# A change to a kernel

A Trainium2 kernel in raw Bass. Each change is traced through the code before it is run; then its result is given, and at the end why.

## The inputs

From the reference program:

~~~python
kernel_name = 'mk_prb_d1_jaxref_r4_551a56'
~~~

The reference program's inputs, by name, type and shape:

~~~text
L0_attn_x: float32 [8, 1024, 512]
L0_attn_Wq: float32 [256, 512]
L0_attn_Wk: float32 [256, 512]
L0_attn_Wv: float32 [512, 512]
L0_attn_Wog: float32 [512, 512]
L0_attn_Wig: float32 [8, 512]
L0_attn_big: float32 [8]
L0_attn_Wfg: float32 [8, 512]
L0_attn_bfg: float32 [8]
L0_attn_gamma: float32 [8, 64]
L0_attn_Wout: float32 [512, 512]
L0_ffn_w_gate: float32 [2048, 512]
L0_ffn_w_up: float32 [2048, 512]
L0_ffn_w_down: float32 [512, 2048]
~~~

## The kernel

This version passes the check below. Parts that the changes do not touch are left out, as marked.

~~~python
from contextlib import ExitStack
import concourse.bass as bass
from concourse import mybir
ALU = mybir.AluOpType
ACT = mybir.ActivationFunctionType
AX = mybir.AxisListType
F32 = mybir.dt.float32
F32R = mybir.dt.float32r
F16 = mybir.dt.float16
BF16 = mybir.dt.bfloat16
I32 = mybir.dt.int32
R_MAX = bass.bass_isa.ReduceOp.max
P = 128
D = 512
KC = D // P
BATCH, SEQ = 8, 1024
BLOCK = 256
NCH = BLOCK // P
NB = BATCH * SEQ // BLOCK
PER_SEQ = SEQ // BLOCK
NH, DQ, DV = 8, 32, 64
NG = 2
HG = NH // NG
VW = DV + 2
GW = HG * VW
HID = 2048
NJ = HID // P
GR = 40
NU = 2 * NH * DQ
XS = 2.0 ** 8
# ... lines 31 to 37 stand in the diff
         "ffn6", "st0", "ffn7", "ffn8", "st1", "ffn9", "ffn10", "st2", "ffn11", "hoT0", "ffn12", "st3", "o1",
         "ffn13", "att0", "ffn14", "ffn15", "xT0", "xT1", "hoT1", "att1"])
NUSE = len(USES)
# ... lines 41 to 44 left out
def uses_told(b, before=NUSE):
    return sum(n in TELLS for n in USES[b:before:3])
# ... lines 47 to 58 left out
AFTER[13] = ["att0", "scale1"]
AFTER[14] = ["heads1"]
AFTER[15] = ["xT0", "xT1", "hoT1"]
# ... lines 62 to 73 stand in the diff
    def step(self, ins):
        self.k += 1
        ins.then_inc(self.sem, 1)
    def settle(self, eng, i):
        eng.wait_ge(self.sem, i * self.per + self.k)
    def close(self):
        assert self.k == self.per, (self.k, self.per)
def mlstm_mlp_kernel(nc, x, w_dram, gate_bias, gamma, out):
    ctx = ExitStack()
    with ctx:
        def sb(name, shape, dt):
            return ctx.enter_context(nc.sbuf_tensor(name, shape, dt))
        def pb(name):
            return ctx.enter_context(nc.psum_tensor(name, [P, 512], F32))
        def sem(name):
            return ctx.enter_context(nc.semaphore(name))
        wt = {n: sb(f"parts_{n}", [P, 2, c], F16) for n, c in WCOLS.items()}
# ... lines 91 to 93 left out
        w_o = wt["o"][:, :, :].rearrange("p h (k f) -> p h k f", k=KC)
        w_g = wt["g"][:, :, :].rearrange("p h (k f) -> p h k f", k=KC)
        w_u = wt["u"][:, :, :].rearrange("p h (k f) -> p h k f", k=KC)
# ... lines 97 to 105 stand in the diff
        keep = sb("keep", [P, NB + 1], F32)
        amax = sb("amax", [P, NS], F32)
# ... lines 108 to 165 stand in the diff
        hsum, mu, den, rden, vsum, var, rd, fac = (small[:, 24 + 8 * n:32 + 8 * n] for n in range(8))
        m_carry = small[0:NH, 96:97]
        decay = small[:, 100:100 + NG * NCH].rearrange("p (g c) -> p g c", g=NG)
# ... lines 169 to 175 stand in the diff
        w_scaled = sem("w_scaled")
        w_hi = sem("w_hi")
        w_split = sem("w_split")
        w_unscaled = sem("w_unscaled")
        consts = sem("consts")
        dve_set = sem("dve_set")
        pool_set = sem("pool_set")
        ready_set = sem("ready_set")
        first_xt = sem("first_xt")
        x_loaded = sem("x_loaded")
# ... lines 186 to 190 left out
        stats_ready = sem("stats_ready")
        factors_ready = sem("factors_ready")
        xn_ready = sem("xn_ready")
        xt_hi = sem("xt_hi")
        xt_ready = sem("xt_ready")
        log_f_ready = sem("log_f_ready")
        rows_ready = sem("rows_ready")
        we_ready = sem("we_ready")
        parts_ready = sem("parts_ready")
        pair_ready = sem("pair_ready")
        e_full = sem("e_full")
# ... lines 202 to 208 stand in the diff
        state_ready = sem("state_ready")
        centered = sem("centered")
        squared = sem("squared")
# ... lines 212 to 221 left out
        dve_own = sem("dve_own")
        pool_own = sem("pool_own")
        def bank(name):
            return work[bank_no(name)]
        def free_of(name):
            return work_free[bank_no(name)]
        def wait_bank(eng, i, name):
            n, b = USES.index(name), bank_no(name)
            eng.wait_ge(work_free[b], START + i * uses_told(b) + uses_told(b, n))
            if n >= 3 and USES[n - 3].startswith("xT"):
                eng.wait_ge(xt_ready, NCH * (i + 1) + int(USES[n - 3][-1]) + 1)
        def wait_full(eng, i, name):
            eng.wait_ge(work_full, i * NUSE + USES.index(name) + 1)
        def wait_drained(eng, i, name):
            b = bank_no(name)
            eng.wait_ge(work_free[b], START + i * uses_told(b) + uses_told(b, USES.index(name)) + 1)
        block = ctx.enter_context(nc.Block())
        x_blocks = x.rearrange("(i c p) d -> i p c d", c=NCH, p=P)
        out_blocks = out.rearrange("(i c p) d -> i p c d", c=NCH, p=P)
        @block.sync
# ... lines 242 to 256 stand in the diff
                sp.wait_ge(res_done, START + NCH * (i + 1))
                sp.dma_start(out_blocks[bass.ds(i, 1), :, :, :], res).then_inc(out_stored, 16)
            sp.wait_ge(x_loaded, 16 * (NB + 1))
            sp.wait_ge(out_stored, START + 16 * NB)
        @block.gpsimd
        def _(pool):
            g = nc.gpsimd
            own_k = [0]
            def link(ins):
# ... lines 266 to 282 stand in the diff
                                     pattern=[[-1, NH]], channel_multiplier=1))
            link(g.memset(pair_r[:, :, :].bitcast(F32), 0.0))
            for first in (64, 96):
                link(g.affine_select(out=pair_r[:, :, :], in_=pair_r[:, :, :].bitcast(F32),
                                     compare_op=ALU.not_equal, fill=1.0, base=-first,
                                     pattern=[[-1, NH], [0, P]], channel_multiplier=1))
# ... lines 289 to 297 left out
            link(g.memset(keep[:, 0:NB + 1:PER_SEQ], 0.0))
            link(g.memset(ln_eps[:, :], LN_EPS))
            link(g.memset(xs[:, :], XS))
# ... lines 301 to 339 stand in the diff
                                    diag[0:GR, :].unsqueeze(2).broadcast_to((GR, NH, P)),
                                    ALU.mult).then_inc(pair_ready, 1)
                pool.wait_ge(parts_ready, i + 1)
                pair(0)
                for j in range(NJ):
                    pool.wait_ge(h_hi, i * NJ + j + 1)
# ... lines 346 to 351 stand in the diff
                        if step.startswith("scale"):
                            pool.wait_ge(var_ready, i * NCH + int(step[-1]) + 1)
                            g.tensor_tensor(rd, var, half_pow[:, :], ALU.pow).then_inc(rd_ready, 1)
                        if step == "mean_var":
                            pool.wait_ge(stats_ready, NCH * (i + 2))
                            norm_factors(i, own)
                own.close()
# ... lines 359 to 373 stand in the diff
            def norm_x(i):
                act.wait_ge(factors_ready, i + 1)
# ... lines 376 to 387 stand in the diff
                s.activation(tg[0:GR, :], bank("gates")[0:GR, 0:BLOCK], ACT.Tanh, bias=bias[:, 0:1],
                             scale=unscale[0:GR, 0:1]).then_inc(free_of("gates"), 1)
                wait_drained(act, i, "gates")
                own.step(s.activation(lf[0:NH, :], tg[32:32 + NH, :], ACT.Exp, scale=-CAP))
                own.settle(act, i)
                s.activation(lf[0:NH, :], lf[0:NH, :], ACT.Ln, bias=1.0).then_inc(log_f_ready, 1)
                wait_full(act, i, "q")
                s.activation(at["qs"], bank("q")[:, :], ACT.Copy,
                             scale=unscale[:, NS:NS + 1]).then_inc(free_of("q"), 1)
# ... lines 397 to 402 stand in the diff
                                 scale=unscale[:, sc["v"]:sc["v"] + 1]).then_inc(free_of(f"v{c}"), 1)
                act.wait_ge(out_stored, START + 16 * i)
                act.wait_ge(x_loaded, 16 * (i + 1))
                for c in range(NCH):
                    s.activation(res[:, c, :], xin[:, c, :], ACT.Copy).then_inc(res_copied, 1)
                for j in range(NJ):
# ... lines 409 to 411 left out
                    s.activation(tt[:, j % 2, :], bank(f"ffn{j}")[:, 0:BLOCK], ACT.Tanh,
                                 scale=unscale[:, sc["g"]:sc["g"] + 1]).then_inc(tanh_done, 1)
                    wait_drained(act, i, f"ffn{j}")
                    s.activation(hh[:, j % HB, 0, :], tt[:, j % 2, :], ACT.Copy).then_inc(h_hi, 1)
                    if j == 2:
                        act.wait_ge(rows_ready, i + 1)
                        s.activation(we[0:72, :], wr[0:72, :], ACT.Exp).then_inc(we_ready, 1)
                    for step in AFTER[j]:
                        k = int(step[-1]) if step[-1].isdigit() else 0
                        if step == "wT":
                            wait_full(act, i, "wT")
                            s.activation(at["wtok"], bank("wT")[:, 0:NCH * 72], ACT.Copy).then_inc(free_of("wT"), 1)
                        elif step.startswith("es"):
# ... lines 425 to 427 left out
                            s.activation(pm[:, k % 2, :], e_bank[:, :], ACT.Exp).then_inc(exp_done, 1)
                        elif step in ("o0", "o1"):
                            wait_full(act, i, step)
                            act.wait_ge(ho_ready, START + i * NCH + k)
                            s.activation(to, bank(step)[:, :], ACT.Tanh,
                                         scale=unscale[:, sc["o"]:sc["o"] + 1]).then_inc(free_of(step), 1)
                        elif step.startswith("pv"):
                            act.wait_ge(pv_full, i * 4 + k + 1)
                            act.wait_ge(ho_ready, START + i * NCH + k // 2)
                            s.activation(num[:, HG * (k % 2):HG * (k % 2) + HG, :],
                                         o_bank[:, 0:GW].rearrange("p (h e) -> p h e", h=HG),
                                         ACT.Copy).then_inc(num_ready, 1)
                        elif step.startswith("center"):
                            act.wait_ge(centered, i * NCH + k + 1)
                            s.activation(sq, num[:, :, 0:DV], ACT.Square).then_inc(squared, 1)
                        elif step.startswith("hoT"):
                            wait_full(act, i, step)
                            s.activation(ho[:, 0, :, :], bank(step)[:, :].rearrange("p (k t) -> p k t", k=KC),
                                         ACT.Copy).then_inc(ho_hi, 1)
                        elif step == "xn":
                            act.wait_ge(xt_ready, NCH * (i + 1))
# ... lines 449 to 454 left out
        def _(dve):
            d = nc.vector
            k = [0]
            def link(ins):
                k[0] += 1
# ... lines 460 to 481 stand in the diff
                                     ALU.bitwise_and))
# ... lines 483 to 502 stand in the diff
                link(d.tensor_scalar(unscale[:, sc[name]:sc[name] + 1], pow2[:, sc[name]:sc[name] + 1], f, None,
                                     ALU.mult))
            link(d.tensor_scalar(unscale[:, NS:NS + 1], unscale[:, sc["qk"]:sc["qk"] + 1], float(DQ) ** -0.5, None,
                                 ALU.mult))
            link(d.tensor_tensor(unscale[:, NS + 1:NS + 2], pow2[:, sc["g"]:sc["g"] + 1],
                                 pow2[:, sc["u"]:sc["u"] + 1], ALU.mult))
# ... lines 509 to 535 stand in the diff
                d.scalar_tensor_tensor(out=res[:, c, :], in0=bank(f"att{c}")[:, :],
                                       scalar=unscale[:, sc["out"]:sc["out"] + 1], in1=res[:, c, :],
                                       op0=ALU.mult, op1=ALU.add).then_inc(free_of(f"att{c}"), 1)
            with dve.Fori(0, NB) as i:
                own = Count(dve_own, DVE_OWN)
                dve.wait_ge(log_f_ready, i + 1)
                own.step(d.tensor_scalar(lf[0:NH, :], lf[0:NH, :], -1.0, None, ALU.mult))
                own.step(d.tensor_scalar(ip[0:NH, :], tg[0:NH, :], CAP, None, ALU.mult))
                own.settle(dve, i)
                own.step(d.tensor_tensor_scan(bc[0:NH, :], restart[:, :], lf[0:NH, :], 0.0, ALU.mult, ALU.add))
                own.step(d.tensor_tensor_scan(mm[0:NH, :], lf[0:NH, :], ip[0:NH, :], m_carry, ALU.add, ALU.max))
                own.settle(dve, i)
                own.step(d.tensor_tensor(uu[0:NH, :], mm[0:NH, :], bc[0:NH, :], ALU.subtract))
                own.step(d.tensor_tensor(aa[0:NH, :], ip[0:NH, :], bc[0:NH, :], ALU.subtract))
                own.settle(dve, i)
                for c in range(NCH):
                    span, end = slice(c * P, (c + 1) * P), c * P + P - 1
                    prev = m_carry if c == 0 else mm[0:NH, c * P - 1:c * P]
                    own.step(d.tensor_scalar(wr[0:NH, span], uu[0:NH, span], prev, -1.0, ALU.subtract, ALU.mult))
                    own.step(d.tensor_scalar(wr[32:32 + NH, span], aa[0:NH, span], uu[0:NH, end:end + 1], None,
                                             ALU.subtract))
                d.tensor_scalar(wr[64:64 + NH, :], mm[0:NH, :], -1.0, None, ALU.mult).then_inc(rows_ready, 1)
# ... lines 558 to 560 left out
                own.settle(dve, i)
                own.step(d.tensor_scalar(m_carry, mm[0:NH, BLOCK - 1:BLOCK], keep[0:NH, bass.ds(i + 1, 1)], None,
                                         ALU.mult))
# ... lines 564 to 573 stand in the diff
                    own.step(d.scalar_tensor_tensor(out=tt[:, j % 2, :], in0=tt[:, j % 2, :], scalar=1.0,
                                                    in1=b[:, 0:BLOCK], op0=ALU.add, op1=ALU.mult))
                    own.settle(dve, i)
                    d.scalar_tensor_tensor(out=tt[:, j % 2, :], in0=tt[:, j % 2, :], scalar=HS,
                                           in1=b[:, BLOCK:2 * BLOCK], op0=ALU.mult,
                                           op1=ALU.mult).then_inc(free_of(f"ffn{j}"), 1)
                    for step in AFTER[j]:
# ... lines 581 to 587 stand in the diff
                            wb = bank("wbc")[:, :].rearrange("p (g t) -> p g t", g=NG)
                            wait_full(dve, i, "wbc")
                            wait_drained(dve, i, "q")
                            d.tensor_tensor(at["qi"], at["qs"], bank("wbc")[:, :], ALU.mult).then_inc(qi_ready, 1)
                            d.tensor_copy(decay, wb[:, :, P - 1:BLOCK:P]).then_inc(free_of("wbc"), 1)
                        elif step == "kT":
                            wait_full(dve, i, "kT")
                            wait_drained(dve, i, "wT")
                            d.tensor_tensor(kt[:, :, :].rearrange("p c (h e) -> p c h e", h=NH),
                                            bank("kT")[:, :].rearrange("p (c h e) -> p c h e", c=NCH, h=NH),
# ... lines 598 to 607 stand in the diff
                            wait_drained(dve, i, "wbc")
                            d.tensor_tensor(upd, own_head[:, :], bank(f"st{k_}")[:, 0:GW],
                                            ALU.mult).then_inc(free_of(f"st{k_}"), 1)
                            wait_drained(dve, i, f"st{k_}")
                            d.scalar_tensor_tensor(out=state[:, g, :], in0=state[:, g, :],
                                                   scalar=decay[:, g, c:c + 1], in1=upd, op0=ALU.mult,
                                                   op1=ALU.add).then_inc(state_ready, 1)
                            if k_ == 3:
                                dve.wait_ge(state_ready, START + i * 5 + 4)
                                d.tensor_scalar(at["state"], at["state"], keep[:, bass.ds(i + 1, 1)], None,
                                                ALU.mult).then_inc(state_ready, 1)
                        elif step.startswith("center"):
                            dve.wait_ge(num_ready, START + i * 4 + 2 * k_ + 2)
# ... lines 621 to 624 left out
                            d.tensor_tensor(num[:, :, 0:DV], num[:, :, 0:DV],
                                            mu.unsqueeze(2).broadcast_to((P, NH, DV)),
                                            ALU.subtract).then_inc(centered, 1)
# ... lines 628 to 635 left out
                        elif step.startswith("scale"):
                            dve.wait_ge(squared, i * NCH + k_ + 1)
# ... lines 638 to 673 left out
        def _(pe):
            t = nc.tensor
            def three(dst, w, a, first, last):
                t.matmul(dst, w[0], a[0], start=first, stop=False, skip_group_check=True)
                t.matmul(dst, w[0], a[1], start=False, stop=False, skip_group_check=True)
                return t.matmul(dst, w[1], a[0], start=False, stop=last, skip_group_check=True)
            def by_feature(dst, w, f0, f1):
                for k in range(KC):
                    mm_ = three(dst, (w[:, 0, k, f0:f1], w[:, 1, k, f0:f1]), (xt[:, k, 0, :], xt[:, k, 1, :]),
                                k == 0, k == KC - 1)
                return mm_
            def by_token(dst, c, w):
                span = slice(c * P, (c + 1) * P)
                for k in range(KC):
                    mm_ = three(dst, (xt[:, k, 0, span], xt[:, k, 1, span]), (w[:, 0, k, :], w[:, 1, k, :]),
# ... lines 689 to 697 left out
            with pe.Fori(0, NB) as i:
                def down(j):
                    pe.wait_ge(h_ready, i * NJ + j + 1)
                    for c in range(NCH):
                        if j == 0:
                            pe.wait_ge(res_done, START + i * NCH)
                        span = slice(c * P, (c + 1) * P)
                        h = hh[:, j % HB, :, :]
                        mm_ = three(acc[c][:, :], (h[:, 0, span], h[:, 1, span]), (w_d[:, 0, j, :], w_d[:, 1, j, :]),
                                    j == 0, j == NJ - 1)
                        if j == NJ - 1:
                            mm_.then_inc(acc_full, 1)
                def project(c):
                    wait_drained(pe, i, f"hoT{c}")
                    for n in range(KC):
                        mm_ = three(bank(f"att{c}")[:, :], (ho[:, 0, n, :], ho[:, 1, n, :]),
                                    (w_out[:, 0, n, :], w_out[:, 1, n, :]), n == 0, n == KC - 1)
                    mm_.then_inc(work_full, 1)
                pe.wait_ge(xt_ready, NCH * (i + 1))
                wait_bank(pe, i, "gates")
                by_feature(bank("gates")[0:GR, 0:BLOCK], w_gates, 0, GR).then_inc(work_full, 1)
                for name, f in (("q", 0), ("k", NH * DQ)):
                    wait_bank(pe, i, name)
                    for g in range(NG):
                        mm_ = by_feature(bank(name)[:, g * BLOCK:(g + 1) * BLOCK], w_qk, f + g * P, f + (g + 1) * P)
                    mm_.then_inc(work_full, 1)
                for c in range(NCH):
                    wait_bank(pe, i, f"v{c}")
                    by_token(bank(f"v{c}")[:, :], c, w_v).then_inc(work_full, 1)
                for j in range(NJ):
# ... lines 728 to 730 left out
                    by_feature(bank(name)[:, BLOCK:2 * BLOCK], w_u, j * P, (j + 1) * P).then_inc(work_full, 1)
                    if j >= 2:
                        down(j - 2)
                    for step in AFTER[j]:
# ... lines 735 to 737 left out
                        if step == "wT":
                            pe.wait_ge(we_ready, i + 1)
                            for c in range(NCH):
                                tr = t.transpose(bank(step)[:, c * 72:(c + 1) * 72], we[0:72, c * P:(c + 1) * P],
# ... lines 742 to 750 stand in the diff
                            for c in range(NCH):
                                for g in range(NG):
                                    n = c * NG + g
                                    tr = t.transpose(bank(step)[:, n * P:(n + 1) * P], kf[:, g, c * P:(c + 1) * P],
                                                     ident[:, :])
                            tr.then_inc(work_full, 1)
                        elif step.startswith("es"):
                            c, g = k // 2, k % 2
# ... lines 759 to 771 stand in the diff
                            c, g = k // 2, k % 2
                            span = slice(c * P, (c + 1) * P)
                            pe.wait_ge(qi_ready, i + 1)
                            pe.wait_ge(state_ready, START + i * 5 + (k - 1 if c else 0))
                            pe.wait_ge(num_ready, START + i * 4 + k)
# ... lines 777 to 779 left out
                            pe.wait_ge(p_ready, START + i * 4 + k + 1)
                            for h in range(HG):
                                mm_ = t.matmul(o_bank[:, h * VW:(h + 1) * VW], pm[:, k % 2, h * P:(h + 1) * P],
                                               v[:, c, g * HG + h, :], start=False, stop=(h == HG - 1),
                                               skip_group_check=True)
                            mm_.then_inc(pv_full, 1)
# ... lines 786 to 790 left out
                        elif step.startswith("hoT"):
                            pe.wait_ge(ho_ready, START + i * NCH + k + 1)
# ... lines 793 to 835 left out
~~~

## The check

Each version is built for the chip and then run in the instruction-level simulator with its race detector on. The run must end, and the outputs must be finite and agree with the reference within bounds. A version can fail by a data race, a semaphore race, a deadlock, NaN or inf, wrong values, a read of memory that it has not written, or a refusal by the build. The simulator fills memory that was never written with NaN and refuses most reads of bytes that still belong to an earlier tile.

## Change 1, to the kernel above

~~~diff
--- before.py
+++ after.py
@@ -31,7 +31,7 @@
 WS = 2.0 ** 14
 HS = 2.0 ** -50
 OS = 2.0 ** 10
-MASKED = -30000.0
+QKS = 2.0 ** 5
 CAP = 15.0
 LN_EPS, EPS = 1e-5, 1e-6
 USES = (["gates", "q", "k", "v0", "v1", "ffn0", "ffn1", "ffn2", "ffn3", "wT", "wbc", "ffn4", "kT", "ffn5", "o0",
@@ -62,12 +62,12 @@
 WCOLS = {"gates": KC * GR, "qk": KC * NU, "v": KC * D, "o": KC * D, "g": KC * HID, "u": KC * HID, "d": NJ * D,
          "out": KC * D}
 WNAMES = list(WCOLS)
-HALF = 8192
-ROUNDS = [(1, ["gates", "qk", "v", "o"]), (0, ["g"]), (1, ["u"]), (0, ["d"]), (1, ["out"])]
+PIECES = {n: 4 if c > 4096 else 1 for n, c in WCOLS.items()}
+ROUNDS = [["gates", "qk", "v", "o"], ["g"], ["u"], ["d"], ["out"]]
+SMALL_COLS = sum(WCOLS[n] for n in ROUNDS[0])
 NS = len(WNAMES)
-U_ROUND = 2
 START = 1
-DVE_OWN = 55
+DVE_OWN = 57
 class Count:
     def __init__(self, sem, per):
         self.sem, self.per, self.k = sem, per, 0
@@ -97,9 +97,7 @@
         w_d = wt["d"][:, :, :].rearrange("p h (j f) -> p h j f", j=NJ)
         w_out = wt["out"][:, :, :].rearrange("p h (k f) -> p h k f", k=KC)
         ident = sb("ident", [P, P], F32)
-        ident_b = sb("ident_b", [P, P], BF16)
-        mask = sb("mask", [P, HG, P], BF16)
-        spread = sb("spread", [P, NG, P], F32)
+        spread = sb("spread", [P, NG, P], F32R)
         diag = sb("diag", [P, NH], F32)
         own_head = sb("own_head", [P, GW], F32)
         restart = sb("restart", [NH, BLOCK], F32)
@@ -108,58 +106,72 @@
         amax_all = sb("amax_all", [P, NS], F32)
         pow2 = sb("pow2", [P, NS], F32)
         wscale = sb("wscale", [P, NS], F32)
-        unscale = sb("unscale", [P, NS + 2], F32)
+        unscale = sb("unscale", [P, NS + 4], F32)
+        amax_piece = sb("amax_piece", [P, 4], F32)
         bias = sb("bias", [GR, 1], F32)
         gam = sb("gam", [P, KC], F32)
         half_pow = sb("half_pow", [P, NH], F32)
-        begun = sb("begun", [1, 10], F32)
+        begun = sb("begun", [1, 12], F32)
         ln_eps = sb("ln_eps", [P, NCH], F32)
         xs = sb("xs", [P, NCH], F32)
         minus_xs = sb("minus_xs", [P, NCH], F32)
         sc = {n: i for i, n in enumerate(WNAMES)}
         xt = sb("xt", [P, KC, 2, BLOCK], F16)
+        we_r = sb("we_r", [GR, BLOCK], F32R)
         pair_r = sb("pair_r", [P, NH, P], F32R)
         pair_l = sb("pair_l", [P, BLOCK], F32R)
-        sizes = [("qs", 512), ("qi", 512), ("qb", 2048), ("kf", 512), ("kt", 512), ("v", NCH * NH * VW), ("to", 512),
-                 ("pm", 1024), ("tg", 256), ("lf", 256), ("ip", 256), ("bc", 256), ("mm", 256), ("uu", 256),
-                 ("aa", 256), ("wr", 256), ("uhl", 256), ("state", NG * GW), ("upd", GW), ("num", NH * VW),
-                 ("sq", 512), ("hof", 512), ("hoh", 512), ("tt", 512), ("hh", 768), ("res", 1024), ("wtok", NCH * 72),
-                 ("small", 160)]
-        first_x = max(sum(n for _, n in sizes), 2 * HALF - 2048)
-        cols = first_x + 2048
-        arena = sb("arena", [P, cols], F32)
+        sizes = [("qs", 512), ("qi", 512), ("kf", 512), ("kt", 512), ("qb", 2048), ("xn", 1024),
+                 ("v", NCH * NH * VW), ("to", 512), ("pm", 1024), ("tg", 256), ("lf", 256), ("ip", 256), ("bc", 256),
+                 ("mm", 256), ("wr", 256), ("uhl", 256), ("state", NG * GW), ("upd", GW), ("num", NH * VW),
+                 ("hof", 512), ("hoh", 512), ("kp", 512), ("tt", 512), ("hh", 768), ("res", 1024),
+                 ("wtok", NCH * 72), ("xin", 1024)]
         at, off = {}, 0
+        starts = {}
         for name, n in sizes:
-            at[name] = arena[:, off:off + n]
+            starts[name] = off
             off += n
-        stage = [arena[:, 0:HALF], arena[:, HALF:2 * HALF]]
-        xin = arena[:, first_x:first_x + 1024].rearrange("p (c d) -> p c d", c=NCH)
-        xn = arena[:, first_x + 1024:first_x + 2048].rearrange("p (c d) -> p c d", c=NCH)
+        arena = sb("arena", [P, off], F32)
+        for name, n in sizes:
+            at[name] = arena[:, starts[name]:starts[name] + n]
+        assert starts["xn"] >= WCOLS["out"] and starts["to"] <= SMALL_COLS
+        assert SMALL_COLS + WCOLS["d"] <= starts["xin"]
+        stage, o = {}, 0
+        for name in ROUNDS[0]:
+            stage[name] = arena[:, o:o + WCOLS[name]]
+            o += WCOLS[name]
+        stage["g"] = wt["u"][:, :, :].rearrange("p h n -> p (h n)").bitcast(F32)
+        stage["u"] = wt["d"][:, :, :].rearrange("p h n -> p (h n)").bitcast(F32)
+        stage["d"] = arena[:, SMALL_COLS:SMALL_COLS + WCOLS["d"]]
+        stage["out"] = arena[:, 0:WCOLS["out"]]
+        xin = at["xin"].rearrange("p (c d) -> p c d", c=NCH)
+        xn = at["xn"].rearrange("p (c d) -> p c d", c=NCH)
         qs = at["qs"].rearrange("p (g t) -> p g t", g=NG)
         qi = at["qi"].rearrange("p (g t) -> p g t", g=NG)
-        qb = at["qb"].rearrange("p (g h t) -> p g h t", g=NG, h=HG)
+        qb = at["qb"].bitcast(F16).rearrange("p (a g h t) -> p a g h t", a=2, g=NG, h=HG)
         kf = at["kf"].rearrange("p (g t) -> p g t", g=NG)
         kt = at["kt"].rearrange("p (c f) -> p c f", c=NCH)
         v = at["v"].rearrange("p (c h e) -> p c h e", c=NCH, h=NH)
         to = at["to"]
         pm = at["pm"].rearrange("p (b n) -> p b n", b=2)
-        tg, lf, ip, bc, mm = (at[n] for n in ("tg", "lf", "ip", "bc", "mm"))
-        uu, aa, wr = at["uu"], at["aa"], at["wr"]
+        tg, lf, ip, bc, mm, wr = (at[n] for n in ("tg", "lf", "ip", "bc", "mm", "wr"))
+        uu, aa = bc, ip
         we = at["tg"]
         uhl = at["uhl"].bitcast(F32R)
         a_hi = at["lf"].bitcast(F32R)
         state = at["state"].rearrange("p (g n) -> p g n", g=NG)
         upd = at["upd"]
         num = at["num"].rearrange("p (h e) -> p h e", h=NH)
-        sq = at["sq"].rearrange("p (h e) -> p h e", h=NH)
+        sq = at["hof"].rearrange("p (h e) -> p h e", h=NH)
         hof = at["hof"]
+        qp = at["hof"].bitcast(F16).rearrange("p (a g t) -> p a g t", a=2, g=NG)
+        kp = at["kp"].bitcast(F16).rearrange("p (a g t) -> p a g t", a=2, g=NG)
         ho = at["hoh"].bitcast(F16).rearrange("p (a k t) -> p a k t", a=2, k=KC)
         tt = at["tt"].rearrange("p (b t) -> p b t", b=2)
         HB = 3
         hh = at["hh"].bitcast(F16).rearrange("p (b a t) -> p b a t", b=HB, a=2)
         res = at["res"].rearrange("p (c d) -> p c d", c=NCH)
         wtok = at["wtok"].rearrange("p (c r) -> p c r", c=NCH)
-        small = at["small"]
+        small = sb("small", [P, 112], F32)[:, :]
         bn6 = small[:, 0:12].rearrange("p (c s) -> p c s", c=NCH)
         mean_var = small[:, 12:16].rearrange("p (c s) -> p c s", c=NCH)
         shift, rstd = small[:, 16:18], small[:, 18:20]
@@ -169,7 +181,7 @@
         work = [pb(f"work{n}") for n in range(3)]
         acc = [pb(f"acc{c}") for c in range(NCH)]
         e_bank, s_bank, o_bank = pb("e_bank"), pb("s_bank"), pb("o_bank")
-        w_loaded = [sem(f"w_loaded{n}") for n in range(len(ROUNDS))]
+        w_loaded = {n: [sem(f"w_loaded_{n}{k}") for k in range(PIECES[n])] for n in WNAMES}
         small_loaded = sem("small_loaded")
         w_max = sem("w_max")
         w_max_all = sem("w_max_all")
@@ -202,7 +214,11 @@
         s_full = sem("s_full")
         exp_done = sem("exp_done")
         p_ready = sem("p_ready")
+        qk_hi = sem("qk_hi")
+        kp_ready = sem("kp_ready")
         qb_ready = sem("qb_ready")
+        masked = sem("masked")
+        we_split = sem("we_split")
         qi_ready = sem("qi_ready")
         pv_full = sem("pv_full")
         num_ready = sem("num_ready")
@@ -242,15 +258,18 @@
         def _(sp):
             sp.dma_start(bias[:, :], gate_bias).then_inc(small_loaded, 16)
             sp.dma_start(gam[:, :], gamma).then_inc(small_loaded, 16)
-            for r, (half, names) in enumerate(ROUNDS):
-                if r >= 2:
-                    sp.wait_ge(w_split, sum(len(n) for _, n in ROUNDS[:r - 1]))
-                o = 0
-                for n in names:
-                    sp.dma_start(stage[half][:, o:o + WCOLS[n]], w_dram[n]).then_inc(w_loaded[r], 16)
-                    o += WCOLS[n]
-            sp.wait_ge(w_split, sum(len(n) for _, n in ROUNDS[:U_ROUND + 1]))
+            def load(n):
+                step = WCOLS[n] // PIECES[n]
+                for k in range(PIECES[n]):
+                    span = slice(k * step, (k + 1) * step)
+                    sp.dma_start(stage[n][:, span], w_dram[n][:, span]).then_inc(w_loaded[n][k], 16)
+            for n in ROUNDS[0]:
+                load(n)
             sp.dma_start(xin, x_blocks[0, :, :, :]).then_inc(x_loaded, 16)
+            for n in ("g", "u", "d"):
+                load(n)
+            sp.wait_ge(w_split, len(ROUNDS[0]))
+            load("out")
             with sp.Fori(0, NB) as i:
                 sp.wait_ge(res_copied, NCH * (i + 1))
                 sp.dma_start(xin, x_blocks[bass.ds((i + 1) % NB, 1), :, :, :]).then_inc(x_loaded, 16)
@@ -266,17 +285,25 @@
                 own_k[0] += 1
                 ins.then_inc(pool_set, 1)
                 pool.wait_ge(pool_set, own_k[0])
+            def norm_factors(i, own):
+                own.step(g.tensor_tensor(rstd, mean_var[:, :, 1], ln_eps[:, :], ALU.add))
+                own.settle(pool, i)
+                own.step(g.tensor_tensor(rstd, rstd, half_pow[:, 0:NCH], ALU.pow))
+                own.settle(pool, i)
+                own.step(g.tensor_tensor(shift, rstd, minus_xs[:, :], ALU.mult))
+                own.settle(pool, i)
+                own.step(g.tensor_tensor(rstd, rstd, xs[:, :], ALU.mult))
+                g.tensor_tensor(shift, shift, mean_var[:, :, 0], ALU.mult).then_inc(factors_ready, 1)
+            link(g.memset(m_carry, 0.0))
             link(g.memset(ident[:, :], 0.0))
             link(g.affine_select(out=ident[:, :], in_=ident[:, :], compare_op=ALU.not_equal, fill=1.0, base=0,
                                  pattern=[[-1, P]], channel_multiplier=1))
-            link(g.tensor_copy(ident_b[:, :], ident[:, :]))
-            link(g.memset(mask[:, :, :], 0.0))
-            link(g.affine_select(out=mask[:, :, :], in_=mask[:, :, :], compare_op=ALU.is_ge, fill=MASKED, base=0,
-                                 pattern=[[0, HG], [1, P]], channel_multiplier=-1))
-            link(g.memset(spread[:, :, :], 0.0))
+            link(g.memset(spread[:, :, :].bitcast(F32), 0.0))
             spread4 = spread[:, :, :].rearrange("p g (h d) -> p g h d", h=HG)
-            link(g.affine_select(out=spread4, in_=spread4, compare_op=ALU.not_equal, fill=1.0, base=0,
-                                 pattern=[[-HG, NG], [-1, HG], [0, DQ]], channel_multiplier=1))
+            for first in (0, 32):
+                link(g.affine_select(out=spread4, in_=spread4.bitcast(F32), compare_op=ALU.not_equal, fill=1.0,
+                                     base=-first, pattern=[[-HG, NG], [-1, HG], [0, DQ]], channel_multiplier=1))
+            link(g.memset(we_r[:, :].bitcast(F32), 0.0))
             link(g.memset(diag[:, :], 0.0))
             for first in (0, 32):
                 link(g.affine_select(out=diag[:, :], in_=diag[:, :], compare_op=ALU.not_equal, fill=1.0, base=-first,
@@ -301,39 +328,33 @@
             link(g.memset(minus_xs[:, :], -XS))
             g.memset(half_pow[:, :], -0.5).then_inc(consts, 1)
             done = 0
-            for _, names in ROUNDS:
+            for r, names in enumerate(ROUNDS):
                 a, b = sc[names[0]], sc[names[-1]] + 1
                 done += len(names)
                 pool.wait_ge(w_max, done)
                 g.partition_all_reduce(amax_all[:, a:b], amax[:, a:b], P, R_MAX).then_inc(w_max_all, 1)
+                if r == 0:
+                    pool.wait_ge(w_split, len(ROUNDS[0]))
+                    link(g.memset(at["qb"], 0.0))
+                    link(g.memset(v[:, :, :, DV:DV + 1], 1.0))
+                    link(g.memset(v[:, :, :, DV + 1:VW], 0.0))
+                    pool.wait_ge(stats_ready, NCH)
+                    first = Count(pool_set, 0)
+                    first.k = own_k[0]
+                    norm_factors(0, first)
+                    own_k[0] = first.k
             pool.wait_ge(w_split, NS)
             link(g.memset(wr, 0.0))
             link(g.memset(tg, 0.0))
             link(g.memset(uhl.bitcast(F32), 0.0))
             link(g.memset(at["state"], 0.0))
-            link(g.memset(at["qb"], 0.0))
-            link(g.memset(v[:, :, :, DV:DV + 1], 1.0))
-            link(g.memset(v[:, :, :, DV + 1:VW], 0.0))
             for n, started in enumerate((*work_free, out_stored, res_done, exp_done, p_ready, num_ready, ho_ready,
                                          state_ready)):
                 g.memset(begun[0:1, n:n + 1], 0.0).then_inc(started, START)
-            g.memset(small, 0.0).then_inc(ready_set, 1)
+            g.memset(begun[0:1, 10:11], 0.0).then_inc(ready_set, 1)
             pool.wait_ge(ready_set, 1)
-            def norm_factors(i, own):
-                own.step(g.tensor_tensor(rstd, mean_var[:, :, 1], ln_eps[:, :], ALU.add))
-                own.settle(pool, i)
-                own.step(g.tensor_tensor(rstd, rstd, half_pow[:, 0:NCH], ALU.pow))
-                own.settle(pool, i)
-                own.step(g.tensor_tensor(shift, rstd, minus_xs[:, :], ALU.mult))
-                own.settle(pool, i)
-                own.step(g.tensor_tensor(rstd, rstd, xs[:, :], ALU.mult))
-                g.tensor_tensor(shift, shift, mean_var[:, :, 0], ALU.mult).then_inc(factors_ready, 1)
-            pool.wait_ge(stats_ready, 2)
-            first = Count(pool_set, 0)
-            first.k = own_k[0]
-            norm_factors(0, first)
             with pool.Fori(0, NB) as i:
-                own = Count(pool_own, 4)
+                own = Count(pool_own, 8)
                 def pair(c):
                     g.tensor_tensor(pair_r[0:GR, :, :],
                                     uhl[0:GR, c * P:(c + 1) * P].bitcast(F32).unsqueeze(1).broadcast_to((GR, NH, P)),
@@ -346,6 +367,14 @@
                     g.tensor_tensor(hh[:, j % HB, 1, :], tt[:, j % 2, :], hh[:, j % HB, 0, :],
                                     ALU.subtract).then_inc(h_ready, 1)
                     for step in AFTER[j]:
+                        if step.startswith("es"):
+                            k = int(step[-1])
+                            pool.wait_ge(exp_done, START + i * 4 + k + 1)
+                            own.step(g.tensor_tensor(begun[0:1, 10:11], half_pow[0:1, 0:1], half_pow[0:1, 1:2],
+                                                     ALU.add))
+                            rows = pm[:, k % 2, :].rearrange("p (h t) -> p h t", h=HG)
+                            g.affine_select(out=rows, in_=rows, compare_op=ALU.is_ge, fill=0.0, base=0,
+                                            pattern=[[0, HG], [1, P]], channel_multiplier=-1).then_inc(masked, 1)
                         if step == "es1":
                             pool.wait_ge(e_full, i * 4 + 2)
                             pair(1)
@@ -359,15 +388,14 @@
         @block.scalar
         def _(act):
             s = nc.scalar
-            n = 0
-            for r, (half, names) in enumerate(ROUNDS):
-                o = 0
-                for name in names:
-                    n += 1
+            def high_parts(r):
+                done = sum(len(n) for n in ROUNDS[:r])
+                for name in ROUNDS[r]:
                     act.wait_ge(w_scaled, r + 1)
-                    s.activation(wt[name][:, 0, :], stage[half][:, o:o + WCOLS[name]], ACT.Copy,
+                    if name in ("u", "d"):
+                        act.wait_ge(w_split, done)
+                    s.activation(wt[name][:, 0, :], stage[name], ACT.Copy,
                                  scale=wscale[:, sc[name]:sc[name] + 1]).then_inc(w_hi, 1)
-                    o += WCOLS[name]
             def x_high(i, c, src):
                 s.activation(xt[:, :, 0, c * P:(c + 1) * P], src.rearrange("p (k t) -> p k t", k=KC),
                              ACT.Copy).then_inc(xt_hi, 1)
@@ -376,12 +404,16 @@
                 for c in range(NCH):
                     s.activation(xn[:, c, :], xin[:, c, :], ACT.Identity, bias=shift[:, c:c + 1],
                                  scale=rstd[:, c:c + 1]).then_inc(xn_ready, 1)
-            act.wait_ge(w_unscaled, 1)
-            act.wait_ge(ready_set, 1)
+            high_parts(0)
+            act.wait_ge(w_split, len(ROUNDS[0]))
             norm_x(0)
             for c in range(NCH):
                 act.wait_ge(first_xt, c + 1)
                 x_high(0, c, (e_bank, s_bank)[c][:, :])
+            for r in range(1, len(ROUNDS)):
+                high_parts(r)
+            act.wait_ge(w_unscaled, 1)
+            act.wait_ge(ready_set, 1)
             with act.Fori(0, NB) as i:
                 own = Count(act_own, 1)
                 wait_full(act, i, "gates")
@@ -397,6 +429,9 @@
                 wait_full(act, i, "k")
                 s.activation(at["kf"], bank("k")[:, :], ACT.Copy,
                              scale=unscale[:, sc["qk"]:sc["qk"] + 1]).then_inc(free_of("k"), 1)
+                wait_drained(act, i, "k")
+                s.activation(qp[:, 0, :, :], qs, ACT.Copy, scale=unscale[:, NS + 2:NS + 3]).then_inc(qk_hi, 1)
+                s.activation(kp[:, 0, :, :], kf, ACT.Copy, scale=unscale[:, NS + 2:NS + 3]).then_inc(qk_hi, 1)
                 for c in range(NCH):
                     wait_full(act, i, f"v{c}")
                     s.activation(v[:, c, :, 0:DV], bank(f"v{c}")[:, :].rearrange("p (h e) -> p h e", h=NH), ACT.Copy,
@@ -460,22 +495,30 @@
                 ins.then_inc(dve_set, 1)
                 dve.wait_ge(dve_set, k[0])
             def maxima(r):
-                half, names = ROUNDS[r]
-                dve.wait_ge(w_loaded[r], 16 * len(names))
-                o = 0
-                for name in names:
-                    w = stage[half][:, o:o + WCOLS[name]]
+                for name in ROUNDS[r]:
+                    w = stage[name]
                     if name == "out":
                         dve.wait_ge(small_loaded, 32)
+                        dve.wait_ge(w_loaded[name][0], 16)
                         for c in range(KC):
                             link(d.tensor_scalar(w[:, c * D:(c + 1) * D], w[:, c * D:(c + 1) * D], gam[:, c:c + 1],
                                                  None, ALU.mult))
-                    d.tensor_reduce(amax[:, sc[name]:sc[name] + 1], w, AX.X, ALU.max,
-                                    apply_absolute_value=True).then_inc(w_max, 1)
-                    o += WCOLS[name]
-            def split(r, done):
-                half, names = ROUNDS[r]
-                a, b = sc[names[0]], sc[names[-1]] + 1
+                    n = PIECES[name]
+                    step = WCOLS[name] // n
+                    for p in range(n):
+                        dve.wait_ge(w_loaded[name][p], 16)
+                        to_ = amax_piece[:, p:p + 1] if n > 1 else amax[:, sc[name]:sc[name] + 1]
+                        ins = d.tensor_reduce(to_, w[:, p * step:(p + 1) * step], AX.X, ALU.max,
+                                              apply_absolute_value=True)
+                        if n > 1:
+                            link(ins)
+                        else:
+                            ins.then_inc(w_max, 1)
+                    if n > 1:
+                        d.tensor_reduce(amax[:, sc[name]:sc[name] + 1], amax_piece[:, 0:n], AX.X,
+                                        ALU.max).then_inc(w_max, 1)
+            def scales(r):
+                a, b = sc[ROUNDS[r][0]], sc[ROUNDS[r][-1]] + 1
                 dve.wait_ge(w_max_all, r + 1)
                 link(d.tensor_scalar(amax_all[:, a:b], amax_all[:, a:b], 1e-30, None, ALU.max))
                 link(d.tensor_scalar(pow2[:, a:b].bitcast(I32), amax_all[:, a:b].bitcast(I32), 0x7F800000, None,
@@ -483,20 +526,36 @@
                 link(d.reciprocal(wscale[:, a:b], pow2[:, a:b]))
                 d.tensor_scalar(wscale[:, a:b], wscale[:, a:b], WS, None, ALU.mult).then_inc(w_scaled, 1)
                 dve.wait_ge(w_scaled, r + 1)
-                o = 0
-                for n, name in enumerate(names):
+            def low_parts(r):
+                done = sum(len(n) for n in ROUNDS[:r])
+                for n, name in enumerate(ROUNDS[r]):
                     dve.wait_ge(w_hi, done + n + 1)
-                    d.scalar_tensor_tensor(out=wt[name][:, 1, :], in0=stage[half][:, o:o + WCOLS[name]],
+                    d.scalar_tensor_tensor(out=wt[name][:, 1, :], in0=stage[name],
                                            scalar=wscale[:, sc[name]:sc[name] + 1], in1=wt[name][:, 0, :],
                                            op0=ALU.mult, op1=ALU.subtract).then_inc(w_split, 1)
-                    o += WCOLS[name]
+            def stats(step):
+                for c in range(NCH):
+                    step(d.bn_stats(bn6[:, c, :], xin[:, c, :]))
+            def means():
+                for c in range(NCH):
+                    d.bn_aggr(mean_var[:, c, :], bn6[:, c, :]).then_inc(stats_ready, 1)
+            def x_low(i, c, src):
+                dve.wait_ge(xt_hi, NCH * i + c + 1)
+                d.tensor_tensor(xt[:, :, 1, c * P:(c + 1) * P], src.rearrange("p (k t) -> p k t", k=KC),
+                                xt[:, :, 0, c * P:(c + 1) * P], ALU.subtract).then_inc(xt_ready, 1)
             maxima(0)
-            done = 0
-            for r in range(len(ROUNDS)):
-                split(r, done)
-                done += len(ROUNDS[r][1])
-                if r + 1 < len(ROUNDS):
-                    maxima(r + 1)
+            scales(0)
+            dve.wait_ge(x_loaded, 16)
+            stats(link)
+            means()
+            low_parts(0)
+            for r in range(1, len(ROUNDS)):
+                maxima(r)
+                scales(r)
+                if r == 1:
+                    for c in range(NCH):
+                        x_low(0, c, (e_bank, s_bank)[c][:, :])
+                low_parts(r)
             back = 1.0 / (XS * WS)
             for name, f in (("gates", back / CAP), ("qk", back), ("v", back), ("o", back / 2), ("g", back / 2),
                             ("out", 1.0 / (WS * OS * 2))):
@@ -509,27 +568,14 @@
             link(d.tensor_tensor(unscale[:, NS + 1:NS + 2], unscale[:, NS + 1:NS + 2],
                                  pow2[:, sc["d"]:sc["d"] + 1], ALU.mult))
             link(d.tensor_scalar(unscale[:, NS + 1:NS + 2], unscale[:, NS + 1:NS + 2], 2.0 ** 5 / WS, None, ALU.mult))
+            link(d.tensor_scalar(unscale[:, NS + 2:NS + 3], wscale[:, sc["qk"]:sc["qk"] + 1], QKS / WS, None,
+                                 ALU.mult))
+            link(d.tensor_scalar(unscale[:, NS + 3:NS + 4], pow2[:, sc["qk"]:sc["qk"] + 1], 1.0 / QKS, None,
+                                 ALU.mult))
+            link(d.tensor_tensor(unscale[:, NS + 3:NS + 4], unscale[:, NS + 3:NS + 4], unscale[:, NS + 3:NS + 4],
+                                 ALU.mult))
             dve.wait_ge(small_loaded, 32)
             d.tensor_scalar(bias[:, :], bias[:, :], 1.0 / CAP, None, ALU.mult).then_inc(w_unscaled, 1)
-            def stats(own):
-                for c in range(NCH):
-                    own.step(d.bn_stats(bn6[:, c, :], xin[:, c, :]))
-            def means():
-                for c in range(NCH):
-                    d.bn_aggr(mean_var[:, c, :], bn6[:, c, :]).then_inc(stats_ready, 1)
-            def x_low(i, c, src):
-                dve.wait_ge(xt_hi, NCH * i + c + 1)
-                d.tensor_tensor(xt[:, :, 1, c * P:(c + 1) * P], src.rearrange("p (k t) -> p k t", k=KC),
-                                xt[:, :, 0, c * P:(c + 1) * P], ALU.subtract).then_inc(xt_ready, 1)
-            dve.wait_ge(x_loaded, 16)
-            dve.wait_ge(ready_set, 1)
-            first = Count(dve_set, 0)
-            first.k = k[0]
-            stats(first)
-            first.settle(dve, 0)
-            means()
-            for c in range(NCH):
-                x_low(0, c, (e_bank, s_bank)[c][:, :])
             def add_mlstm(i, c):
                 wait_full(dve, i, f"att{c}")
                 dve.wait_ge(res_copied, i * NCH + c + 1)
@@ -564,10 +610,15 @@
                 own.step(d.tensor_tensor(uhl[32:32 + NH, :], uu[0:NH, :], uhl[0:NH, :].bitcast(F32), ALU.subtract))
                 d.tensor_tensor(pair_l[96:96 + NH, :], aa[0:NH, :], a_hi[0:NH, :].bitcast(F32),
                                 ALU.subtract).then_inc(parts_ready, 1)
-                wait_drained(dve, i, "q")
+                dve.wait_ge(qk_hi, 2 * (i + 1))
+                own.step(d.scalar_tensor_tensor(out=qp[:, 1, :, :], in0=qs, scalar=unscale[:, NS + 2:NS + 3],
+                                                in1=qp[:, 0, :, :], op0=ALU.mult, op1=ALU.subtract))
+                d.scalar_tensor_tensor(out=kp[:, 1, :, :], in0=kf, scalar=unscale[:, NS + 2:NS + 3],
+                                       in1=kp[:, 0, :, :], op0=ALU.mult, op1=ALU.subtract).then_inc(kp_ready, 1)
+                own.settle(dve, i)
                 for h in range(HG):
                     rows = slice(h * DQ, (h + 1) * DQ)
-                    d.tensor_copy(qb[rows, :, h, :], qs[rows, :, :]).then_inc(qb_ready, 1)
+                    d.tensor_copy(qb[rows, :, :, h, :], qp[rows, :, :, :]).then_inc(qb_ready, 1)
                 for j in range(NJ):
                     b = bank(f"ffn{j}")
                     dve.wait_ge(tanh_done, i * NJ + j + 1)
@@ -581,7 +632,13 @@
                         k_ = int(step[-1]) if step[-1].isdigit() else 0
                         if step == "stats":
                             dve.wait_ge(x_loaded, 16 * (i + 2))
-                            stats(own)
+                            stats(own.step)
+                        elif step == "wT":
+                            dve.wait_ge(we_ready, i + 1)
+                            own.step(d.tensor_copy(we_r[0:NH, :], we[0:NH, :]))
+                            own.settle(dve, i)
+                            d.tensor_tensor(we_r[32:32 + NH, :], we[0:NH, :], we_r[0:NH, :].bitcast(F32),
+                                            ALU.subtract).then_inc(we_split, 1)
                         elif step == "mean_var":
                             means()
                         elif step == "wbc":
@@ -598,10 +655,11 @@
                                             wtok[:, :, 32:32 + NH].unsqueeze(3).broadcast_to((P, NCH, NH, DQ)),
                                             ALU.mult).then_inc(free_of("kT"), 1)
                         elif step.startswith("es"):
-                            dve.wait_ge(exp_done, START + i * 4 + k_ + 1)
                             dve.wait_ge(s_full, i * 4 + k_ + 1)
-                            d.tensor_tensor(pm[:, k_ % 2, :], pm[:, k_ % 2, :], s_bank[:, :],
-                                            ALU.mult).then_inc(p_ready, 1)
+                            dve.wait_ge(masked, i * 4 + k_ + 1)
+                            d.scalar_tensor_tensor(out=pm[:, k_ % 2, :], in0=s_bank[:, :],
+                                                   scalar=unscale[:, NS + 3:NS + 4], in1=pm[:, k_ % 2, :],
+                                                   op0=ALU.mult, op1=ALU.mult).then_inc(p_ready, 1)
                         elif step.startswith("pv"):
                             c, g = k_ // 2, k_ % 2
                             wait_full(dve, i, f"st{k_}")
@@ -742,9 +800,10 @@
                                                  ident[0:72, 0:72])
                             tr.then_inc(work_full, 1)
                         elif step == "wbc":
+                            pe.wait_ge(we_split, i + 1)
                             for g in range(NG):
-                                mm_ = t.matmul(bank(step)[:, g * BLOCK:(g + 1) * BLOCK], spread[0:72, g, :],
-                                               we[0:72, :], start=True, stop=True)
+                                mm_ = t.matmul(bank(step)[:, g * BLOCK:(g + 1) * BLOCK], spread[0:GR, g, :],
+                                               we_r[:, :], start=True, stop=True)
                             mm_.then_inc(work_full, 1)
                         elif step == "kT":
                             wait_drained(pe, i, "k")
@@ -759,13 +818,13 @@
                             span = slice(c * P, (c + 1) * P)
                             pe.wait_ge(pair_ready, i * NCH + c + 1)
                             pe.wait_ge(exp_done, START + i * 4 + k)
-                            t.matmul(e_bank[:, :], ident_b[:, :], mask[:, :, :], start=True, stop=False)
-                            t.matmul(e_bank[:, :], pair_l[:, span], pair_r[:, g * HG:(g + 1) * HG, :], start=False,
+                            t.matmul(e_bank[:, :], pair_l[:, span], pair_r[:, g * HG:(g + 1) * HG, :], start=True,
                                      stop=True).then_inc(e_full, 1)
                             pe.wait_ge(qb_ready, (i + 1) * HG)
+                            pe.wait_ge(kp_ready, i + 1)
                             pe.wait_ge(p_ready, START + i * 4 + k)
-                            t.matmul(s_bank[:, :], kf[:, g, span], qb[:, g, :, span], start=True,
-                                     stop=True).then_inc(s_full, 1)
+                            three(s_bank[:, :], (kp[:, 0, g, span], kp[:, 1, g, span]),
+                                  (qb[:, 0, g, :, span], qb[:, 1, g, :, span]), True, True).then_inc(s_full, 1)
                         elif step in ("o0", "o1"):
                             by_token(bank(step)[:, :], k, w_o).then_inc(work_full, 1)
                         elif step.startswith("pv"):
~~~

### Trace

1. The diff, in order.
- Constants: `MASKED` becomes `QKS`; `HALF` and `U_ROUND` go; `PIECES`, `ROUNDS`, `SMALL_COLS` are new; `DVE_OWN` goes from 55 to 57.
- Buffers: `ident_b` and `mask` go; `spread` becomes F32R; `unscale` gets 4 extra columns; `amax_piece`, `we_r` and a separate `small` appear.
- Arena: new layout; new `kp`; `uu, aa = bc, ip`; `sq` and `qp` lie on `hof`; staging uses `wt["u"]`, `wt["d"]` and the arena.
- Semaphores: `w_loaded` per piece; new `qk_hi`, `kp_ready`, `masked`, `we_split`.
- sync: piecewise loads, x early.
- gpsimd: `m_carry` memset, early factors, `pool_own` 4 to 8, `affine_select` on `pm`.
- scalar: `high_parts`, early `norm_x(0)`, fp16 high parts of q and k.
- vector: `maxima`, `scales`, `low_parts`, early stats, `qp`/`kp` low parts, `we_r`, fused `es` product.
- tensor: `wbc` in F32R, no mask matmul, `three` into `s_bank`.

2. Arena starts in fp32 columns: `qs` 0, `qi` 512, `kf` 1024, `kt` 1536, `qb` 2048, `xn` 4096, `v` 5120, `to` 6176, `pm` 6688, `tg` 7712, `lf` 7968, `ip` 8224, `bc` 8480, `mm` 8736, `wr` 8992, `uhl` 9248, `state` 9504, `upd` 10032, `num` 10296, `hof` 10824, `hoh` 11336, `kp` 11848, `tt` 12360, `hh` 12872, `res` 13640, `wtok` 14664, `xin` 14808, end 15832. `SMALL_COLS` is 160 + 3*2048 = 6304, and 6304 + 8192 = 14496, at most 14808. All three asserted conditions hold.

3. Does staging get overwritten early? `stage["out"]` is 0:2048, loaded after `sp.wait_ge(w_split, len(ROUNDS[0]))`. The `qb` and `v` memsets wait for the same count and lie outside both `out` and `d`. High parts of `u` overwrite staged `g` only after `w_split` 5, and those of `d` overwrite staged `u` after `w_split` 6, by `act.wait_ge(w_split, done)`. The later memsets of `wr`, `tg`, `uhl` and state wait for `NS`. This closes.

4. Does the prologue cycle? Round 0: `w_max` 4, `w_max_all` 1, `w_scaled` 1, `w_hi` 1 to 4, `w_split` 4. The factors need only `stats_ready` 2, which DVE raises before `low_parts(0)`. ACT then normalizes and waits for `first_xt`; DVE does maxima and scales of round 1, then `x_low`, which waits for `xt_hi`. ACT reaches `high_parts(1)` afterwards with `w_scaled` already 2. Last round: `w_scaled` 5, `w_hi` 8, `w_split` 8. The printed streams have no cycle. PE's initial transposes are left out, so their own waits cannot be checked.

5. DVE drops `dve.wait_ge(ready_set, 1)`. Who orders `m_carry` and the initialised buffers? The `m_carry` memset is linked on Pool before the first `w_max_all` increment, which DVE awaits in `scales`. The arena memsets reach DVE through ACT's `ready_set` wait followed by `log_f_ready`. This closes. `small` tops out at column 104 of 112.

6. `amax_piece`: each piece reduction is linked; the final reduction is followed, before any reuse, by the `w_max_all` wait. Four pieces of 2048 columns each have their own load semaphore, and each is awaited at 16. This closes.

7. Now the aliases `uu, aa = bc, ip`, against the unchanged DVE loop. The printed order is:
`own.step(d.tensor_tensor(uu[0:NH, :], mm[0:NH, :], bc[0:NH, :], ALU.subtract))`
`own.step(d.tensor_tensor(aa[0:NH, :], ip[0:NH, :], bc[0:NH, :], ALU.subtract))`
`own.settle(dve, i)`.
Both lines stand between the hunks and are not edited. Formerly `uu` and `aa` had their own columns, so the two subtractions were independent. Now the first writes columns 8480:8736, rows 0 to 7, and the second reads those very bytes as `bc`.

8. Is there a wait between them? `Count.step` only does `ins.then_inc(self.sem, 1)`; the wait is in `settle`. At i = 0, the preceding settle waits for `dve_own` 4 (two steps, then the two scans). The `uu` step raises it to 5 and the `aa` step to 6; the next settle waits for 6, after both. At a middle i = 16 the same waits are 16*57+4 and 16*57+6; at i = 31, 31*57+4 and 31*57+6. No wait on the fifth increment exists in any trip.

9. Could engine order close it? The Trainium skill's Vector engine page says that the DRAIN does not make a same-engine read-after-write safe and that such a pair needs a semaphore; with no wait, stale data has been measured on trn2. So issue order does not order the write of `uu` before the read of `bc`. The accesses are unordered on every trip.

10. What would either outcome give? If the read sees the new bytes, `aa = ip - (mm - bc)` in place of `ip - bc`, which is wrong: it feeds `wr[32:40]`, `a_hi` and `pair_l`. Only an entirely stale read would give the intended number. A values failure therefore lies behind the race. The in-place `aa` over `ip` is itself elementwise and harmless; the second scan, which reads `ip`, was settled before it.

11. `DVE_OWN`: the diff adds one step for `qp` low and one for `we_r`, so 55 + 2 = 57. That leaves no room for a hidden additional step, and `settle` in the `wT` branch follows its copy. The count agrees. Pool: 4 factor steps plus one per `es0` to `es3` gives 8, as written.

12. Masking after Exp: Pool waits for `exp_done` k+1, selects in `pm[k % 2]`, and raises `masked`; DVE waits for it, and `p_ready` follows. `pm` is SBUF, legal for Pool. The predicate t - p >= 0 keeps the same half as before. Could Exp of unmasked entries overflow? The gate inputs are not printed, so this stays open.

13. `s_bank`: `three(..., True, True)` starts on the first matmul only, with 512 fp32 columns, one bank. `qb` in F16 holds 2*2*4*256 = 4096 elements, matching 2048 fp32, and is zeroed first. Scalings: q and k each carry QKS over pow2, and the product is multiplied by (pow2/QKS) squared. This closes.

14. `wbc`: `we_r` is zeroed by Pool, rows 0:8 and 32:40 are written by DVE, and PE waits for `we_split`. K is 40 on both operands. This closes. `sq` and `qp` on `hof`: `qp` is used up by `qb_ready` before the heads; the order of `sq` against the transposes depends partly on left-out lines.

15. Weighing: the certain fault is step 8, the write of `uu` onto `bc` and the read of `bc` by the next DVE instruction with no wait, met in the first trip. Wrong `aa` values follow only later, in the output comparison. The forecast is a data race reported first, with wrong values as the next most likely form.

Verdict before the run: it fails with a data race (chance of passing: 4 in 100).

### Result

The version failed with a data race.

~~~text
RaceCondition: Single-core race (core 0)
READ(arena) without proper synchronization with prior op WRITE(arena) which is DVE instruction #77, but this READ is only synchronized with DVE instructions through #76.
Prior Instruction I-861 : DVE TensorTensor wait:S[dve_own]>=R[DVE_tmp_858] out=[dt.float32@arena_set+8480:[[15832, 8], [1, 256]]] in=[dt.float32@arena_set+8736:[[15832, 8], [1, 256]], dt.float32@arena_set+8480:[[15832, 8], [1, 256]]] op=AluOpType.subtract  update:S[dve_own]++1
Current Instruction I-862 : DVE TensorTensor out=[dt.float32@arena_set+8224:[[15832, 8], [1, 256]]] in=[dt.float32@arena_set+8224:[[15832, 8], [1, 256]], dt.float32@arena_set+8480:[[15832, 8], [1, 256]]] op=AluOpType.subtract  update:S[dve_own]++1
~~~

## Trying a fix

Steps 7 and 8 found this fault: I-861 is the `uu` step, DVE #77, writing 8480; I-862 is the `aa` step, whose `bc` operand at 8480 is covered only through #76. A repair must compute `aa` first and settle before `uu` overwrites `bc`.

~~~diff
--- before.py
+++ after.py
@@ -592,6 +592,7 @@
                 own.step(d.tensor_tensor_scan(mm[0:NH, :], lf[0:NH, :], ip[0:NH, :], m_carry, ALU.add, ALU.max))
                 own.settle(dve, i)
+                own.step(d.tensor_tensor(aa[0:NH, :], ip[0:NH, :], bc[0:NH, :], ALU.subtract))
+                own.settle(dve, i)
                 own.step(d.tensor_tensor(uu[0:NH, :], mm[0:NH, :], bc[0:NH, :], ALU.subtract))
-                own.step(d.tensor_tensor(aa[0:NH, :], ip[0:NH, :], bc[0:NH, :], ALU.subtract))
                 own.settle(dve, i)
                 for c in range(NCH):
~~~

`aa` now reads the original `bc` and overwrites only `ip`, which the settled scan no longer needs. The added `settle` orders that read before `uu` writes `bc`. It adds no step, so `DVE_OWN` stays 57, and no space changes. The remaining risk is a second fault the early stop hid, perhaps in the reuse of `hof`, the Pool masking or the exponent's range. A pass is the likelier outcome. Chance of passing: 77 in 100.

The patched version passed the check.

The pass confirms that computing `aa` first, with a wait before `uu` overwrites `bc`, satisfies the check and leaves no second fault visible to it; the patched version was not run on a chip. The patch cures the fault and keeps both aliases. It gives up only the freedom of the two subtractions to follow each other without a wait. Whether the reorder without the added `settle` would pass was not tested. The "must" in the try is too strong: columns of its own for `uu` would also separate the two accesses, at the cost of that alias, and this was not tried. That no later line needs the old `bc` or `ip` rests in part on left-out lines, among them 558 to 560.

## Why change 1 failed

The rule is the Trainium skill's, on its Vector engine page: the DRAIN does not make a same-engine read-after-write safe, and AWS's compiler treats such a pair as needing a semaphore. Before the change, the separate `at["uu"]` and `at["aa"]` kept the two subtractions independent.

A chip would probably be harmed (inferred, not run): each column that reads the new bytes gets the wrong `aa` of step 10, and only a stale one gets the intended value. A wait between the two old lines, without the reorder, would order the pair but leave `aa` wrong. For a tile read as a tensor, that page measured staleness only in the writer's last columns, in a bf16 copy; its other stale case is a `[P,1]` scalar operand.

The trace in hindsight. The forecast was right for the right cause: steps 7 and 8 decided it. Step 4 is false in "with `w_scaled` already 2": nothing printed orders ACT after `scales(1)`, since `x_high` needs only `first_xt`; the `act.wait_ge(w_scaled, r + 1)` in `high_parts` does the waiting. Step 4 also errs in "The factors need only `stats_ready` 2": Pool first waits for `w_split` 4, so the factors come after `low_parts(0)`, which still makes no cycle. Step 1 is wrong that `ROUNDS` is new, since it is rewritten, and loose on `unscale`, which goes from `NS + 2` to `NS + 4` and so gains two columns. The totals 15832, 6304 and 8 recount; 57 is 55 plus the two added steps that are printed, and some of the other steps may stand in left-out lines.

The patched version keeps `DVE_OWN = 57` and, within the check, settles the doubts over PE's prologue waits, `Exp` overflow before the mask and `sq` on `hof`. Steps 4 and 14 leaned on left-out lines, as did step 10 for `a_hi`, and step 12 on unprinted gate inputs. The wrong value of step 10 is gone in the patched version, since `aa` is computed first.

To carry over. When a change aliases two names to save space, find every write through one name and every access through the other, in unchanged lines too. For each such pair check that the program order still gives the intended value, and that a read after such a write, or such a write after a read, is ordered by a wait or an explicit drain, same-engine pairs included.
